# A change to a kernel

A Trainium2 kernel in raw Bass. Each change is traced through the code before it is run; then its result is given, and at the end why.

## The inputs

From the reference program:

~~~python
kernel_name = 'mk_audio_tower_d1_tok_audfeat512_r4_9bf9b0'
~~~

The reference program's inputs, by name, type and shape:

~~~text
x: float32 [32, 256, 64]
L0_tok_kernel: float32 [9, 64, 128]
L0_tok_bias: float32 [128]
L0_attn_in_proj_w: float32 [128, 644]
L0_attn_conv_w: float32 [384, 1, 4]
L0_attn_conv_b: float32 [384]
L0_attn_dt_bias: float32 [4]
L0_attn_A_log: float32 [4]
L0_attn_D_skip: float32 [4]
L0_attn_norm_w: float32 [256]
L0_attn_out_proj_w: float32 [256, 128]
L0_ffn_ln_in_g: float32 [128]
L0_ffn_ln_in_b: float32 [128]
L0_ffn_router_w: float32 [128, 16]
L0_ffn_router_b: float32 [16]
L0_ffn_ew1: float32 [16, 128, 512]
L0_ffn_eb1: float32 [16, 512]
L0_ffn_ew2: float32 [16, 512, 128]
L0_ffn_eb2: float32 [16, 128]
L0_ffn_sw1: float32 [128, 256]
L0_ffn_sb1: float32 [256]
L0_ffn_sw2: float32 [256, 128]
L0_ffn_sb2: float32 [128]
L0_ffn_ff_ln_g: float32 [128]
L0_ffn_ff_ln_b: float32 [128]
L0_ffn_ff_w1: float32 [128, 512]
L0_ffn_ff_b1: float32 [512]
L0_ffn_ff_w2: float32 [512, 128]
L0_ffn_ff_b2: float32 [128]
~~~

## The kernel

This version passes the check below. Parts that the changes do not touch are left out, as marked.

~~~python
import concourse.bass as bass
from concourse import mybir
from collections import namedtuple
from contextlib import ExitStack
Unit = namedtuple("Unit", "u n q")
def skewed(eng, body, units, turns=2):
    def unit(i, c):
        return Unit(turns * i + c, i + c // turns, c % turns)
    body(unit(0, 0), None, None)
    body(unit(0, 1), unit(0, 0), None)
    for c in range(turns):
        body(unit(0, c + 2), unit(0, c + 1), unit(0, c))
    rounds = (units - 2) // turns
    with eng.Fori(1, rounds) as i:
        for c in range(turns):
            body(unit(i, c + 2), unit(i, c + 1), unit(i, c))
    for c in range(rounds * turns, units - 2):
        body(unit(0, c + 2), unit(0, c + 1), unit(0, c))
    body(None, unit(0, units - 1), unit(0, units - 2))
    body(None, None, unit(0, units - 1))
def streamed(eng, step, units, turns=2):
    def unit(i, c):
        return Unit(turns * i + c, i + c // turns, c % turns)
    for c in range(turns):
        step(unit(0, c))
    with eng.Fori(1, units // turns) as i:
        for c in range(turns):
# ... lines 28 to 33 stand in the diff
def audio_tower(nc, x2, tok_kernel, tok_bias, in_proj, conv_w, conv_b, dt_bias, A_log, D_skip, norm_w,
                out_proj, ln_g, ln_b, router_w, router_b, ew1, eb1, ew2, eb2, sw1, sb1, sw2, sb2,
                ffg, ffb, fw1, fb1, fw2, fb2, out):
# ... lines 37 to 42 left out
    ds = bass.ds
    SEQS, LIN, CIN, TAPS = 32, 256, 64, 9
    L = LIN - TAPS + 1
    F = 128
    CH = L // 2
    UNITS = SEQS // 2
# ... lines 49 to 54 left out
    E, DH, DSH = 16, 512, 256
    NF = DH // 128
# ... lines 57 to 60 left out
    T = SEQS * L
    BLK = 128
    NBLK = (2 * T) // BLK + E
    NBLK += NBLK % 2
    SLOTS = NBLK * BLK
    CB = E + 1
# ... lines 67 to 73 stand in the diff
        def sb(name, shape, dt=fp32):
            return ctx.enter_context(nc.sbuf_tensor(name, shape, dt))
        def sem(name):
            return ctx.enter_context(nc.semaphore(name))
        ident = sb("ident", [128, 128])
# ... lines 79 to 93 left out
        lng = sb("lng", [128, 1])
        lnb = sb("lnb", [128, 1])
# ... lines 96 to 100 left out
        w_e2b = sb("w_e2b", [CB, F])
        fg = sb("fg", [128, 1])
        fbb = sb("fbb", [128, 1])
# ... lines 104 to 111 stand in the diff
        COMB = sb("COMB", [CH, NCH * CB])
        VAL = sb("VAL", [CH, 2, NCH])
        IDX = sb("IDX", [128, NCH, 2], i32)
        idx_st = [sb(f"idx_st{q}", [128, 8], i32) for q in range(2)]
        EOFF = sb("EOFF", [1, NBLK], i32)
        cumP = sb("cumP", [128, E])
        block_no = sb("block_no", [1, NBLK])
        rev_iota = sb("rev_iota", [128, E])
        st3 = sb("st3", [CH, 4, 6])
        mv3 = sb("mv3", [CH, 4, 2])
        ve3 = sb("ve3", [CH, 4])
# ... lines 123 to 129 stand in the diff
            n = 1
            for k in shape:
                n *= k
            v = arena[0:parts, pos[0]:pos[0] + n]
            pos[0] += n
            assert pos[0] <= ARENA, pos[0]
            if len(shape) == 2:
                v = v.rearrange("p (a b) -> p a b", b=shape[1])
            if len(shape) == 3:
                v = v.rearrange("p (a b c) -> p a b c", b=shape[1], c=shape[2])
            return v
        pos[0] = 0
# ... lines 142 to 146 left out
        small = take(CH, NCH)
        plus_half = take(CH, NCH)
# ... lines 149 to 157 stand in the diff
        assert pos[0] <= 14800
        pos[0] = 0
# ... lines 160 to 197 left out
        pos[0] = max(pos[0], 14800)
# ... lines 199 to 203 left out
        hnT = [take(128, 2, L + PADL) for _ in range(2)]
        pos[0] = 0
# ... lines 206 to 215 stand in the diff
        nmr = take(CH, NCH)
        v64 = [take(CH, NCH) for _ in range(4)]
# ... lines 218 to 223 left out
        sml_blocks = take(1, NBLK)
        assert pos[0] <= staging_at
        pos[0] = staging_at
# ... lines 227 to 230 left out
        pos[0] = staging_at
        pos[0] = 0
# ... lines 233 to 239 stand in the diff
        pos[0] = 0
        GY = [take(CH, 8, F) for _ in range(2)]
# ... lines 242 to 244 left out
        FH = take(128, NF, UT)
        rest = take(CH, 4 * F)
        h_st = take(CH, 4 * F)
        pos[0] = staging_at
        outb = [take(CH, 4 * F) for _ in range(2)]
        rest2 = take(CH, 4 * F)
        psum = ctx.enter_context(nc.psum_tensor("psum", [128, 8, 512], fp32))
        chain_count = {}
        def link(eng, counter, ins):
            chain_count[counter.name] = chain_count.get(counter.name, 0) + 1
            ins.then_inc(counter, 1)
            eng.wait_ge(counter, chain_count[counter.name])
        ld_x = sem("ld_x")
        ld_tok = sem("ld_tok")
        ld_ssm = sem("ld_ssm")
        ld_ffn = sem("ld_ffn")
        ld_experts = sem("ld_experts")
        zeros_ready = sem("zeros_ready")
        slots_zeroed = sem("slots_zeroed")
        pool_step = sem("pool_step")
        dve_step = sem("dve_step")
        pool_turns = sem("pool_turns")
        bands_ready = sem("bands_ready")
        squares_ready = sem("squares_ready")
        row_squares_ready = sem("row_squares_ready")
        windows_ready = sem("windows_ready")
# ... lines 271 to 278 stand in the diff
            @block.sync
            def _(sp):
                sp.dma_start(x_all, x2[:, 0:CIN].rearrange("(n p) c -> p n c", p=128)).then_inc(ld_x, 16)
                kw = tok_kernel.rearrange("k c f -> c k f")
                sp.dma_start(tokw[0:64, 0:5, :], kw[:, 0:TAPS:2, :]).then_inc(ld_tok, 16)
                sp.dma_start(tokw[64:128, 0:4, :], kw[:, 1:TAPS:2, :]).then_inc(ld_tok, 16)
                sp.dma_start(tokb[:, :], rows(tok_bias, CH)).then_inc(ld_tok, 16)
                for dst, src in ((w_in, in_proj), (cw, rows(conv_w, 128)), (cb[:, :], conv_b),
                                 (dtb[:, :], rows(dt_bias, CH)), (a_log[:, :], rows(A_log, CH)),
                                 (d_col[0:64, :], rows(D_skip[0:4:2], 64)),
                                 (d_col[64:128, :], rows(D_skip[1:4:2], 64)), (nw[:, :], norm_w),
                                 (w_out, out_proj.rearrange("(c p) f -> p c f", p=128))):
                    with nc.allow_non_contiguous_dma(reason="small vectors"):
                        sp.dma_start(dst, src).then_inc(ld_ssm, 16)
                for dst, src in ((lng[:, :], ln_g), (lnb[:, :], ln_b), (rw[:, :], router_w),
                                 (rb[:, :], rows(router_b, CH)), (w_s1[:, :], sw1), (b_s1[:, :], sb1),
                                 (w_s2[:, :, :], sw2.rearrange("(c p) f -> p c f", p=128)),
# ... lines 296 to 302 stand in the diff
                zr = x_slots.rearrange("(n p) f -> p n f", p=128)
# ... lines 304 to 314 stand in the diff
                nc.gpsimd.memset(zero_src[:, :, 0:F], 0.0).then_inc(zeros_ready, 1)
                nc.gpsimd.memset(zero_src[:, :, F:F + 1], NO_ROW).then_inc(zeros_ready, 1)
                nc.gpsimd.memset(minus_half[:, :], -0.5)
                nc.gpsimd.memset(plus_half, 0.5)
                nc.gpsimd.memset(euler[:, :], EXP1)
                nc.gpsimd.memset(eps_row[:, :], EPS)
# ... lines 321 to 327 stand in the diff
                nc.gpsimd.memset(diag2, 0.0)
                nc.gpsimd.memset(tri[:, :], 0.0)
                link(pool, pool_step, nc.gpsimd.iota(iota_i, pattern=[[-1, E]], base=E, channel_multiplier=0))
                nc.gpsimd.tensor_copy(rev_iota[:, :], iota_i)
                link(pool, pool_step, nc.gpsimd.iota(iota_b, pattern=[[1, NBLK]], base=0,
# ... lines 333 to 340 left out
                link(pool, pool_step, nc.gpsimd.affine_select(
                    out=ident[:, :], in_=ident[:, :], compare_op=ALU.not_equal, fill=1.0, base=0,
# ... lines 343 to 358 left out
                link(pool, pool_step, nc.gpsimd.tensor_tensor(a_neg[:, 0, :], euler[0:CH, 0:NH], a_log[:, :],
# ... lines 360 to 379 left out
            def _(dve):
                nc.vector.memset(hnT[0], 0.0)
                nc.vector.memset(keep[:, :], 1.0)
                link(dve, dve_step, nc.vector.memset(wait_carrier[:, :], 0.0))
# ... lines 384 to 386 left out
                nc.vector.tensor_reduce(sq, x_sq, AX.X, ALU.add).then_inc(row_squares_ready, 1)
# ... lines 388 to 390 left out
                    nc.vector.tensor_tensor(w_tap[:, k, :], w_in[:, DI:DI + 384], cwv[:, k, :], ALU.mult)
                for c in range(2):
# ... lines 393 to 407 stand in the diff
                                        0.0, None, ALU.max).then_inc(wsq_ready, 1)
                dve.wait_ge(wnorm_ready, 1)
                nc.vector.tensor_scalar(wmix, wnorm, 1.0, None, ALU.is_lt)
                link(dve, dve_step, nc.vector.tensor_scalar(small, wnorm, TOK_EPS, None, ALU.add))
                link(dve, dve_step, nc.vector.reciprocal(wsq, small))
                link(dve, dve_step, nc.vector.tensor_scalar(small, wmix, -1.0, 1.0, ALU.mult, ALU.add))
                link(dve, dve_step, nc.vector.tensor_tensor(wsq, wsq, small, ALU.mult))
                link(dve, dve_step, nc.vector.tensor_tensor(wsq, wsq, wmix, ALU.add))
                link(dve, dve_step, nc.vector.tensor_scalar(scale[:, :], wsq, LAM, None, ALU.mult))
        names = ("x_in0 x_in1 xT_psum xT_ready conv_done conv_scaled tanh_done biased h_ready "
# ... lines 418 to 421 left out
        s = {n: sem("a_" + n) for n in names.split()}
        S = namedtuple("S", s)(**s)
        x_in = (S.x_in0, S.x_in1)
        def stepper(eng, counter):
            at = [0]
            def begin(done):
                at[0] = done
            def step(ins):
                at[0] = at[0] + 1
                ins.then_inc(counter, 1)
                eng.wait_ge(counter, at[0])
            return begin, step
        bank_of = (2, 3, 2, 2, 3)
        with nc.Block() as block:
            x2t = x2.rearrange("(n p) c -> p n c", p=128)
            @block.sync
            def _(sp):
                def load(u):
                    later(sp, S.xT_psum, u.u - 1)
                    sp.dma_start(xin[u.q], x2t[:, ds(4 * u.u, 4), :]).then_inc(x_in[u.q], 16)
                streamed(sp, load, UNITS)
            @block.tensor
            def _(pe):
                def x_transposes(a):
                    pe.wait_ge(x_in[a.q], 16 * (a.n + 1))
                    later(pe, S.hnT_ready, a.u)
                    for j in range(4):
                        last = nc.tensor.transpose(psum[:, 0, j * 128:(j + 1) * 128], xin[a.q][:, j, :],
                                                   ident[:, :])
                    last.then_inc(S.xT_psum, 1)
# ... lines 452 to 561 left out
                def body(a, b, c):
                    if c: scores(c, 0)
                    if b: projection(b, 0)
                    if c: decays(c, 0)
                    if b: projection(b, 1)
                    if a: x_transposes(a)
                    if b: projection(b, 2); dt_projection(b)
                    if c: mix(c, 0)
                    if c: scores(c, 1); decays(c, 1)
                    if a: conv(a)
                    if b: projection(b, 3)
                    if c: mix(c, 1)
                    if b: x_rows(b); projection(b, 4)
                    if c: output(c)
                    if a: hn_transposes(a)
                skewed(pe, body, UNITS)
            @block.scalar
            def _(act):
                def x_copy(a):
                    act.wait_ge(S.xT_psum, a.u + 1)
                    later(act, S.conv_done, a.u)
                    nc.scalar.activation(xT, psum[:, 0, :], ACT.Copy).then_inc(S.xT_ready, 1)
# ... lines 584 to 587 left out
                def relu(a):
                    act.wait_ge(S.biased, a.u + 1)
                    nc.scalar.activation(Hb[:, ds(4 * F * a.u, 4 * F)], v_b, ACT.Relu).then_inc(S.h_ready, 1)
                def hnT_copy(a):
                    act.wait_ge(S.hnT_psum, a.u + 1)
                    later(act, S.ip_ready, 5 * (a.u - 1))
                    nc.scalar.activation(hnT[a.q][:, :, PADL:],
                                         psum[:, 0, 0:UT].rearrange("p (b t) -> p b t", b=2),
                                         ACT.Copy).then_inc(S.hnT_ready, 1)
                def silu(b, k):
# ... lines 598 to 601 left out
                    if k < 2:
                        nc.scalar.activation(Z[b.q][:, k, :], i, ACT.Silu).then_inc(S.ip_used, 1)
# ... lines 604 to 616 left out
                def body(a, b, c):
                    if b: silu(b, 0); silu(b, 1)
                    if a: x_copy(a)
                    if b: silu(b, 2)
                    if c: square(c, 0)
                    if a: tanh(a); relu(a)
                    if b: silu(b, 3)
                    if c: square(c, 1)
                    if b: silu(b, 4)
                    if a: hnT_copy(a)
# ... lines 627 to 661 left out
                def body(a, b, c):
                    if c: gate(c, 0)
                    if b: exp_of(b)
                    if a: add_bias(a)
                    if c: gate(c, 1)
                    if a:
                        own_begin(a.u + 2 * (b.u if b else 0))
                        pool.wait_ge(S.stats_ready, a.u + 1)
                        own(nc.gpsimd.tensor_tensor(ve, mv[:, :, 1], eps_row[0:CH, 0:4], ALU.add))
                        nc.gpsimd.tensor_tensor(rstd, ve, minus_half[0:CH, 0:4], ALU.pow)\
                            .then_inc(S.rstd_ready, 1)
                    if b: decay_of(b, (a.u + 1 if a else UNITS) + 2 * b.u)
                    if c: rr_of(c)
                skewed(pool, body, UNITS)
            @block.vector
            def _(dve):
# ... lines 678 to 703 left out
                def dt_first(b):
                    dve.wait_ge(S.pd_ready, b.u + 1)
                    ins = nc.vector.tensor_tensor(uu.rearrange("p (j h) -> p j h", h=NH),
# ... lines 707 to 812 left out
        B = namedtuple("B", names)(*[sem("b_" + n) for n in names.split()])
        with nc.Block() as block:
# ... lines 815 to 821 left out
            def _(dve):
# ... lines 823 to 840 left out
                def affine(b):
                    dve.wait_ge(B.xT_psum, b.u + 1)
# ... lines 843 to 852 left out
                def body(a, b, c):
                    if a: normed(a)
                    if b: affine(b)
                    if c: logits(c)
                skewed(dve, body, UNITS)
            @block.scalar
            def _(act):
                def body(a, b, c):
                    if a:
                        act.wait_ge(B.xnr_ready, a.u + 1)
                        nc.scalar.activation(XNR[:, ds(4 * F * a.u, 4 * F)],
                                             xnr[a.q].rearrange("p j f -> p (j f)"), ACT.Copy)\
                            .then_inc(B.xnr_used, 1)
                        for j in range(4):
                            h = Hb[:, ds(4 * F * a.u + j * F, F)]
                            nc.scalar.activation(h, h, ACT.Identity, scale=r1p[:, ds(4 * a.u + j, 1)],
                                                 bias=nmr[:, ds(4 * a.u + j, 1)])
                    if b:
                        act.wait_ge(B.hhT_ready, b.u + 1)
                        nc.scalar.activation(HHT[:, ds(512 * b.u, UT)], hhT[b.q], ACT.Copy)\
                            .then_inc(B.hhT_copied, 1)
                skewed(act, body, UNITS)
            @block.tensor
            def _(pe):
                def body(a, b, c):
                    if b:
                        pe.wait_ge(B.xnr_ready, b.u + 1)
                        later(pe, B.hhT_ready, b.u - 1)
                        for j in range(4):
                            last = nc.tensor.transpose(psum[:, b.q, j * CH:(j + 1) * CH], xnr[b.q][:, j, :],
                                                       ident[0:CH, 0:CH])
                        last.then_inc(B.xT_psum, 1)
                    if c:
                        pe.wait_ge(B.hhT_ready, c.u + 1)
                        later(pe, B.lg_ready, c.u - 1)
                        for j in range(4):
                            last = nc.tensor.matmul(psum[0:CH, 2 + c.q, j * E:(j + 1) * E],
                                                    hhT[c.q][:, j * CH:(j + 1) * CH], rw[:, :],
                                                    start=True, stop=True)
                        last.then_inc(B.lg_psum, 1)
                skewed(pe, body, UNITS)
        names = ("diff_ready exp_ready mask_ready ranks_ready pool_own lg2_ready")
        R = namedtuple("R", names)(*[sem("r_" + n) for n in names.split()])
        with nc.Block() as block:
# ... lines 897 to 918 left out
            def _(dve):
                def step(ins):
                    link(dve, dve_step, ins)
                V = nc.vector
                step(V.tensor_reduce(m1, LGg, AX.X, ALU.max))
                V.tensor_tensor(Dg, LGg, over_e(m1), ALU.subtract).then_inc(R.diff_ready, 1)
                step(V.tensor_tensor(Key, LGg, over_e(m1), ALU.is_equal))
                step(V.tensor_tensor(Key, Key, each_g(rev_iota[0:CH, :]), ALU.mult))
                step(V.tensor_reduce(k1, Key, AX.X, ALU.max))
                step(V.tensor_tensor(Oh1, each_g(rev_iota[0:CH, :]), over_e(k1), ALU.is_equal))
                step(V.scalar_tensor_tensor(Lg2, Oh1, -3.0e38, LGg, ALU.mult, ALU.add))
                step(V.tensor_reduce(m2, Lg2, AX.X, ALU.max))
                step(V.tensor_tensor(Key, Lg2, over_e(m2), ALU.is_equal))
                step(V.tensor_tensor(Key, Key, each_g(rev_iota[0:CH, :]), ALU.mult))
                step(V.tensor_reduce(k1, Key, AX.X, ALU.max))
# ... lines 934 to 936 left out
                step(V.tensor_reduce(rs, Ex, AX.X, ALU.add))
                step(V.reciprocal(rs, rs))
                step(V.tensor_tensor(Wk, Oh1, Ex, ALU.mult))
                step(V.tensor_reduce(e1, Wk, AX.X, ALU.add))
                step(V.tensor_tensor(VAL[:, 0, :], e1, rs, ALU.mult))
                step(V.tensor_tensor(Wk, Oh2, Ex, ALU.mult))
                step(V.tensor_reduce(e2, Wk, AX.X, ALU.add))
# ... lines 944 to 954 left out
                step(V.tensor_tensor(cnt, ends, prev, ALU.subtract))
                step(V.tensor_scalar(t0, cnt, (BLK - 1) / 2.0, 1.0 / BLK, ALU.add, ALU.mult))
# ... lines 957 to 959 left out
                step(V.tensor_tensor(t0, cumP[:, :], blocks, ALU.subtract))
                step(V.scalar_tensor_tensor(base, t0, float(BLK), prev, ALU.mult, ALU.subtract))
                step(V.tensor_tensor(CUMe, CUMe, TEe, ALU.subtract))
# ... lines 963 to 966 left out
                step(V.tensor_reduce(m1, Wk, AX.X, ALU.add))
                V.tensor_copy(IDX[0:CH, :, 0], m1)
                step(V.tensor_tensor(Key, Oh2, Lg2, ALU.mult))
                step(V.tensor_reduce(m2, Key, AX.X, ALU.add))
                V.tensor_copy(IDX[0:CH, :, 1], m2)
                blkE = arena[0:1, staging_at:staging_at + NBLK * E].rearrange("p (j e) -> p j e", e=E)
                blkN = sml_blocks
# ... lines 974 to 980 stand in the diff
        C = namedtuple("C", names)(*[sem("c_" + n) for n in names.split()])
        scattered = (C.scat0, C.scat1)
        staged = (C.st_ready0, C.st_ready1)
# ... lines 984 to 997 stand in the diff
                    nc.gpsimd.memset(x_st[q].rearrange("p j k f -> p (j k f)"), 0.0)\
                        .then_inc(staged[q], 1)
                last_slot = pool.to_reg(SLOTS - 1)
                def scatter(u):
                    pool.wait_ge(staged[u.q], u.n + 2)
                    pool.sem_inc(pool_turns)
# ... lines 1004 to 1010 left out
                streamed(pool, scatter, UNITS)
                for q in range(2):
                    pool.wait_ge(scattered[q], 16 * 8 * (UNITS // 2))
            @block.scalar
            def _(act):
                def stage(u):
                    if not isinstance(u.n, int) or u.n > 0:
                        act.wait_ge(scattered[u.q], 128 * u.n)
                    if isinstance(u.n, int) and u.n == 0:
                        act.wait_ge(staged[u.q], 1)
                        act.wait_ge(C.ids_ready, 1)
                    nc.scalar.activation(idx_st[u.q][:, :], IDX[:, ds(4 * u.u, 4), :]
                                         .rearrange("p j k -> p (j k)"), ACT.Copy)
                    nc.scalar.activation(x_st[u.q][0:CH, :, :, F].rearrange("p j k -> p (j k)"),
                                         row_ids[:, ds(8 * u.u, 8)], ACT.Copy)
                    for k in range(2):
                        last = nc.scalar.activation(x_st[u.q][0:CH, :, k, 0:F],
                                                    XNR[:, ds(4 * F * u.u, 4 * F)]
                                                    .rearrange("p (j f) -> p j f", f=F), ACT.Copy)
                    last.then_inc(staged[u.q], 1)
                def body(a, b, c):
                    if a: stage(a)
                    if b:
                        act.wait_ge(C.up_psum, b.u + 1)
                        later(act, C.down_psum, b.u)
                        for k in range(2):
                            last = nc.scalar.activation(SH[:, k, :], psum[:, k, 0:UT], ACT.Silu,
                                                        bias=b_s1[:, k:k + 1])
                        last.then_inc(C.up_used, 1)
                skewed(act, body, UNITS)
            @block.tensor
            def _(pe):
                def body(a, b, c):
                    if b:
                        later(pe, C.up_used, b.u)
                        for k in range(2):
                            last = nc.tensor.matmul(psum[:, k, 0:UT], w_s1[:, k * 128:(k + 1) * 128],
                                                    HHT[:, ds(512 * b.u, UT)], start=True, stop=True)
                        last.then_inc(C.up_psum, 1)
                        pe.wait_ge(C.comb_ready, b.u + 1)
                        later(pe, C.combT_ready, b.u)
                        for j in range(4):
                            last = nc.tensor.transpose(psum[0:CB, 2, j * CH:(j + 1) * CH], comb_st[:, j, :],
                                                       ident[0:CH, 0:CH])
                        last.then_inc(C.comb_psum, 1)
                        pe.wait_ge(C.up_used, b.u + 1)
                        pe.wait_ge(C.combT_ready, b.u + 1)
                        later(pe, C.moe_ready, b.u)
# ... lines 1059 to 1064 left out
                        last.then_inc(C.down_psum, 1)
                skewed(pe, body, UNITS)
            @block.vector
            def _(dve):
                def body(a, b, c):
                    if b:
                        later(dve, C.comb_psum, b.u)
                        nc.vector.tensor_copy(comb_st.rearrange("p j e -> p (j e)"),
                                              COMB[:, ds(4 * CB * b.u, 4 * CB)]).then_inc(C.comb_ready, 1)
                        dve.wait_ge(C.comb_psum, b.u + 1)
                        later(dve, C.down_psum, b.u)
                        nc.vector.tensor_copy(combT, psum[0:CB, 2, 0:UT]).then_inc(C.combT_ready, 1)
                    if c:
                        dve.wait_ge(C.down_psum, c.u + 1)
# ... lines 1079 to 1085 stand in the diff
        y_stored = (X.yst0, X.yst1, X.yst2, X.yst3)
        with nc.Block() as block:
            @block.sync
            def _(sp):
                def load(t):
                    later(sp, X.xT_psum, t.u - 3)
                    later(sp, X.row_ready, t.u - 3)
                    sp.dma_start(xb[t.q], x_slots[ds(BLK * t.u, BLK), :]).then_inc(x_here[t.q], 16)
                streamed(sp, load, NBLK, 4)
# ... lines 1095 to 1126 stand in the diff
                        last.then_inc(X.down_psum, 1)
                skewed(pe, body, NBLK, 4)
            @block.scalar
            def _(act):
# ... lines 1131 to 1143 stand in the diff
            def _(pool):
                last_row = pool.to_reg(CH * 2 * NCH - 1)
                def scatter(t):
                    pool.wait_ge(X.yo_ready, t.u + 1)
                    pool.sem_inc(pool_turns)
                    nc.gpsimd.indirect_dma_start(
                        out=y_tokens, out_offset=bass.IndirectOffsetOnAxis(ap=y_row[t.q], axis=0),
                        in_=YO[t.q], in_offset=None, bounds_check=last_row, oob_is_err=False)\
                        .then_inc(y_stored[t.q], 16)
                streamed(pool, scatter, NBLK, 4)
                for q in range(4):
# ... lines 1155 to 1173 stand in the diff
        y_here = (D.y0, D.y1)
        stored = (D.st0, D.st1)
        with nc.Block() as block:
            outv = out.rearrange("(g p) f -> p g f", p=CH)
            @block.sync
            def _(sp):
                yv = y_tokens.rearrange("(p r) f -> p r f", p=CH)
                def load(u):
                    later(sp, D.mixed, u.u - 1)
                    for p0, p1 in ((0, 112), (112, CH)):
                        sp.dma_start(GY[u.q][p0:p1, :, :], yv[p0:p1, ds(8 * u.u, 8), :])\
                          .then_inc(y_here[u.q], 16)
                def store(u):
                    sp.wait_ge(D.out_ready, u.u + 1)
                    for p0, p1 in ((0, 112), (112, CH)):
# ... lines 1189 to 1198 stand in the diff
            def _(pool):
                own_begin, own = stepper(pool, D.own)
                def body(a, b, c):
                    if a:
                        pool.wait_ge(D.ve_ready, a.u + 1)
                        nc.gpsimd.tensor_tensor(rs3[:, :], ve3[:, :], minus_half[0:CH, 0:4], ALU.pow)\
                            .then_inc(D.rs_ready, 1)
                    if b:
                        pool.wait_ge(D.mixed, b.u + 1)
                        pool.wait_ge(D.h_ready, b.u + 1)
                        later(pool, D.out_ready, b.u)
                        own_begin(b.u)
                        own(nc.gpsimd.tensor_tensor(rest2, h_st, mo[b.q].rearrange("p j f -> p (j f)"), ALU.add))
                        nc.gpsimd.tensor_tensor(rest.rearrange("p (j f) -> p j f", f=F),
                                                rest2.rearrange("p (j f) -> p j f", f=F),
                                                b_f2[:, :].unsqueeze(1).broadcast_to([CH, 4, F]), ALU.add)\
                            .then_inc(D.rest_ready, 1)
                skewed(pool, body, UNITS)
            @block.vector
            def _(dve):
                step_begin, step = stepper(dve, D.dve_own)
                def mixture(a):
                    dve.wait_ge(y_here[a.q], 32 * (a.n + 1))
                    later(dve, D.rest_ready, a.u - 1)
                    for j in range(4):
                        last = nc.vector.scalar_tensor_tensor(
                            mo[a.q][:, j, :], GY[a.q][:, 2 * j, :], VAL[:, 0, ds(4 * a.u + j, 1)],
                            MOE[:, ds(512 * a.u + j * F, F)], ALU.mult, ALU.add)
                    step(last)
                    for j in range(4):
                        last = nc.vector.scalar_tensor_tensor(
                            mo[a.q][:, j, :], GY[a.q][:, 2 * j + 1, :], VAL[:, 1, ds(4 * a.u + j, 1)],
# ... lines 1231 to 1242 left out
                def norm(a):
                    dve.wait_ge(D.rs_ready, a.u + 1)
                    later(dve, D.fhT_psum, a.u)
                    for j in range(4):
                        last = nc.vector.tensor_scalar(fh[:, j, :], mo[a.q][:, j, :], mv3[:, j, 0:1],
                                                       rs3[:, j:j + 1], ALU.subtract, ALU.mult)
# ... lines 1249 to 1254 left out
                def final(c):
                    dve.wait_ge(D.down_psum, c.u + 1)
# ... lines 1257 to 1260 left out
                def body(a, b, c):
                    if b: affine(b)
                    if a:
                        step_begin(3 * a.u)
                        mixture(a)
                        norm(a)
                    if c: final(c)
                skewed(dve, body, UNITS)
            @block.tensor
            def _(pe):
                def body(a, b, c):
                    if b:
                        pe.wait_ge(D.fh_ready, b.u + 1)
                        later(pe, D.fhT_ready, b.u)
                        for j in range(4):
                            last = nc.tensor.transpose(psum[:, 0, j * CH:(j + 1) * CH], fh[:, j, :],
                                                       ident[0:CH, 0:CH])
                        last.then_inc(D.fhT_psum, 1)
                    if c:
                        pe.wait_ge(D.up_used, 4 * c.u + 4)
                        later(pe, D.out_ready, c.u)
                        for j in range(4):
                            for k in range(NF):
                                last = nc.tensor.matmul(psum[0:CH, 5, j * F:(j + 1) * F],
                                                        FH[:, k, j * CH:(j + 1) * CH], w_f2[:, k, :],
                                                        start=(k == 0), stop=(k == NF - 1))
                        last.then_inc(D.down_psum, 1)
                    if b:
                        pe.wait_ge(D.fhT_ready, b.u + 1)
                        for k in range(NF):
                            nc.tensor.matmul(psum[:, 1 + k, 0:UT], w_f1[:, k * 128:(k + 1) * 128], fhT,
                                             start=True, stop=True).then_inc(D.up_psum, 1)
                skewed(pe, body, UNITS)
            @block.scalar
            def _(act):
                def body(a, b, c):
                    if b:
                        later(act, D.rest_ready, b.u)
                        nc.scalar.activation(h_st, Hb[:, ds(4 * F * b.u, 4 * F)], ACT.Copy)\
                            .then_inc(D.h_ready, 1)
                        for k in range(NF):
                            act.wait_ge(D.up_psum, 4 * b.u + k + 1)
                            if k == 0:
                                later(act, D.down_psum, b.u)
                            nc.scalar.activation(FH[:, k, :], psum[:, 1 + k, 0:UT], ACT.Silu,
                                                 bias=b_f1[:, k:k + 1]).then_inc(D.up_used, 1)
                skewed(act, body, UNITS)
def kernel(**inputs):
# ... lines 1309 to 1313 left out
    def cols(v, n):
        return v.reshape(n, 128).T
    arrays = {
# ... lines 1317 to 1319 left out
        "conv_b": cols(w["L0_attn_conv_b"], 3), "dt_bias": w["L0_attn_dt_bias"],
        "A_log": w["L0_attn_A_log"], "D_skip": w["L0_attn_D_skip"],
# ... lines 1322 to 1328 stand in the diff
        "fb2": w["L0_ffn_ff_b2"],
    }
    arrays = {"in_" + k: np.ascontiguousarray(v) for k, v in arrays.items()}
    nc = bacc.Bacc("TRN2", target_bir_lowering=False, num_devices=1)
    fp32 = mybir.dt.float32
    args = [nc.dram_tensor(k, v.shape, fp32, kind="ExternalInput").ap() for k, v in arrays.items()]
    out = nc.dram_tensor("out_tokens", (32 * 248, 128), fp32, kind="ExternalOutput").ap()
# ... lines 1336 to 1338 left out
~~~

## The check

Each version is built for the chip and then run in the instruction-level simulator with its race detector on. The run must end, and the outputs must be finite and agree with the reference within bounds. A version can fail by a data race, a semaphore race, a deadlock, NaN or inf, wrong values, a read of memory that it has not written, or a refusal by the build. The simulator fills memory that was never written with NaN and refuses most reads of bytes that still belong to an earlier tile.

## Change 1, to the kernel above

~~~diff
--- before.py
+++ after.py
@@ -28,6 +28,24 @@
             step(unit(i, c))
     for c in range(units // turns * turns, units):
         step(unit(0, c))
+def ahead(eng, front, back, units, lead, turns=2):
+    def unit(i, c):
+        return Unit(turns * i + c, i + c // turns, c % turns)
+    for c in range(lead):
+        front(unit(0, c))
+    steps = units - lead
+    for c in range(turns):
+        front(unit(0, c + lead))
+        back(unit(0, c))
+    with eng.Fori(1, steps // turns) as i:
+        for c in range(turns):
+            front(unit(i, c + lead))
+            back(unit(i, c))
+    for c in range(steps // turns * turns, steps):
+        front(unit(0, c + lead))
+        back(unit(0, c))
+    for c in range(steps, units):
+        back(unit(0, c))
 def later(eng, counter, value):
     if not isinstance(value, int) or value > 0:
         eng.wait_ge(counter, value)
@@ -67,7 +85,6 @@
     NO_ROW = float(1 << 20)
     EXP1 = 2.718281828459045
     x_slots = nc.dram_tensor("x_slots", (SLOTS, F + 1), fp32, kind="Internal").ap()
-    bias_parts = nc.dram_tensor("bias_parts", (3, E, DH), bf16, kind="Internal").ap()
     y_tokens = nc.dram_tensor("y_tokens", (CH * 2 * NCH, F), fp32, kind="Internal").ap()
     ctx = ExitStack()
     with ctx:
@@ -104,8 +121,7 @@
         w_f1 = sb("w_f1", [128, DH])
         b_f1 = sb("b_f1", [128, NF])
         w_f2 = sb("w_f2", [128, NF, F])
-        bias3 = sb("bias3", [3, E * DH], bf16)
-        ones3 = sb("ones3", [3, BLK], bf16)
+        b_e1 = sb("b_e1", [128, E * NF])
         tri = sb("tri", [CH, CH], bf16)
         ones_sq = sb("ones_sq", [CH, 128], bf16)
         MV = sb("MV", [CH, NCH, 2])
@@ -123,7 +139,7 @@
         rs3 = sb("rs3", [CH, 4])
         b_f2 = sb("b_f2", [CH, F])
         Hb = sb("Hb", [CH, NCH * F])
-        ARENA = 36400
+        ARENA = 36600
         arena = sb("arena", [128, ARENA])
         pos = [0]
         def take(parts, *shape):
@@ -149,9 +165,6 @@
         wmix = take(CH, NCH)
         band = take(128, 4, CH)
         cw = take(128, 384 * KC)
-        b_e1 = take(E, DH)
-        b_e1f = take(E, DH)
-        b_part = take(E, 3, DH // 2).bitcast(bf16)
         zero_src = take(128, 10, F + 1)
         iota_i = take(128, E).bitcast(i32)
         iota_b = take(1, NBLK).bitcast(i32)
@@ -206,10 +219,12 @@
         XNR = take(CH, NCH * F)
         HHT = take(128, UNITS * 512)
         MOE = HHT[0:CH, :]
-        w1 = take(128, E * DH)
-        w2 = take(128, E * DH)
+        after_phase_a = pos[0]
+        EW = DH + NF
+        w1 = take(128, E * EW)
+        w2 = take(128, E * EW)
         staging_at = pos[0]
-        pos[0] = staging_at - 2 * E * DH
+        pos[0] = after_phase_a
         LG = take(CH, NCH * E)
         r12 = take(CH, NCH)
         r1p = take(CH, NCH)
@@ -233,7 +248,7 @@
         xb = [take(128, F + 1) for _ in range(4)]
         y_row = [take(128, 1).bitcast(i32) for _ in range(4)]
         hT = [take(128, F) for _ in range(2)]
-        EH = [take(128, DH) for _ in range(2)]
+        w1_blk = [take(128, EW) for _ in range(4)]
         EHT = [take(128, DH) for _ in range(2)]
         YO = [take(128, F) for _ in range(4)]
         assert pos[0] <= NCH * F
@@ -271,8 +286,6 @@
         wsq_ready = sem("wsq_ready")
         wnorm_ready = sem("wnorm_ready")
         a_ready = sem("a_ready")
-        biases_split = sem("biases_split")
-        bias3_ready = sem("bias3_ready")
         def rows(v, parts):
             return v.rearrange("(a n) -> a n", a=1).partition_broadcast(parts) if len(v.shape) == 1 else v
         with nc.Block() as block:
@@ -296,7 +309,7 @@
                                  (w_e2b[0:E, :], eb2), (w_e2b[E:CB, :], rows(sb2, 1)), (fg[:, :], ffg),
                                  (fbb[:, :], ffb), (w_f1[:, :], fw1), (b_f1[:, :], fb1),
                                  (w_f2[:, :, :], fw2.rearrange("(c p) f -> p c f", p=128)),
-                                 (b_f2[:, :], rows(fb2, CH)), (b_e1, eb1)):
+                                 (b_f2[:, :], rows(fb2, CH)), (b_e1[:, :], eb1)):
                     with nc.allow_non_contiguous_dma(reason="small vectors"):
                         sp.dma_start(dst, src).then_inc(ld_ffn, 16)
                 sp.wait_ge(zeros_ready, 2)
@@ -304,11 +317,6 @@
                 for n in range(0, NBLK, 10):
                     sp.dma_start(zr[:, n:n + 10, :], zero_src)\
                       .then_inc(slots_zeroed, 16)
-                sp.wait_ge(biases_split, 3)
-                sp.dma_start(bias_parts.rearrange("k e h -> e k h"), b_part).then_inc(bias3_ready, 16)
-                sp.wait_ge(bias3_ready, 16)
-                sp.dma_start(bias3[:, :], bias_parts.rearrange("k e h -> k (e h)")).then_inc(bias3_ready, 16)
-                sp.wait_ge(bias3_ready, 32)
                 sp.wait_ge(slots_zeroed, 16 * (NBLK // 10))
             @block.gpsimd
             def _(pool):
@@ -321,7 +329,6 @@
                 nc.gpsimd.memset(ones_col[:, :], 1.0)
                 nc.gpsimd.memset(IDX[:, :, :], 1 << 20)
                 nc.gpsimd.memset(COMB[:, :], 0.25)
-                nc.gpsimd.memset(ones3[:, :], 1.0)
                 nc.gpsimd.memset(ones_sq[:, :], 1.0)
                 nc.gpsimd.memset(band, 1.0)
                 nc.gpsimd.memset(ident[:, :], 0.0)
@@ -393,15 +400,6 @@
                     nc.vector.tensor_scalar(w_out[:, c, :], w_out[:, c, :], nw[:, c:c + 1], None, ALU.mult)
                 dve.wait_ge(ld_ffn, 16 * 16)
                 nc.vector.tensor_scalar(w_s2[:, :, :], w_s2[:, :, :], 0.25, None, ALU.mult)
-                nc.vector.tensor_copy(b_part[:, 0, :], b_e1).then_inc(biases_split, 1)
-                dve.wait_ge(biases_split, 1)
-                link(dve, dve_step, nc.vector.tensor_tensor(b_e1f, b_e1, b_part[:, 0, :],
-                                                            ALU.subtract))
-                nc.vector.tensor_copy(b_part[:, 1, :], b_e1f).then_inc(biases_split, 1)
-                dve.wait_ge(biases_split, 2)
-                link(dve, dve_step, nc.vector.tensor_tensor(b_e1, b_e1f, b_part[:, 1, :],
-                                                            ALU.subtract))
-                nc.vector.tensor_copy(b_part[:, 2, :], b_e1).then_inc(biases_split, 1)
                 dve.wait_ge(windows_ready, 1)
                 nc.vector.tensor_scalar(wsq.rearrange("p (b c) -> p c b", c=2),
                                         psum[0:CH, 0, 0:NCH].rearrange("p (c b) -> p c b", c=2),
@@ -974,7 +972,7 @@
                 step(V.tensor_tensor(blkE, cumP[0:1, :].unsqueeze(1).broadcast_to([1, NBLK, E]),
                                      block_no[:, :].unsqueeze(2).broadcast_to([1, NBLK, E]), ALU.is_le))
                 step(V.tensor_reduce(blkN, blkE, AX.X, ALU.add))
-                step(V.tensor_scalar(blkN, blkN, float(E - 1), float(DH), ALU.min, ALU.mult))
+                step(V.tensor_scalar(blkN, blkN, float(E - 1), float(EW), ALU.min, ALU.mult))
                 V.tensor_copy(EOFF[:, :], blkN)
         names = ("st_ready0 st_ready1 scat0 scat1 wload up_psum up_used comb_ready comb_psum combT_ready "
                  "down_psum moe_ready ids_ready")
@@ -984,14 +982,17 @@
         with nc.Block() as block:
             @block.sync
             def _(sp):
-                sp.dma_start(w1.rearrange("p (e h) -> p e h", e=E),
+                sp.dma_start(w1.rearrange("p (e h) -> p e h", e=E)[:, :, 0:DH],
                              ew1.rearrange("e d h -> d e h")).then_inc(C.wload, 16)
-                sp.dma_start(w2.rearrange("p (g d) -> p g d", d=F),
-                             ew2.rearrange("e (c p) d -> p (e c) d", p=128)).then_inc(C.wload, 16)
-                sp.wait_ge(C.wload, 32)
+                for e in range(E):
+                    sp.dma_start(w2[:, e * EW:e * EW + DH].rearrange("p (c d) -> p c d", d=F),
+                                 ew2[e].rearrange("(c p) d -> p c d", p=128)).then_inc(C.wload, 16)
+                sp.wait_ge(C.wload, 16 * (E + 1))
             @block.gpsimd
             def _(pool):
                 assert 2 * NCH <= F
+                nc.gpsimd.tensor_copy(w1.rearrange("p (e h) -> p e h", e=E)[:, :, DH:EW],
+                                      b_e1[:, :].rearrange("p (e k) -> p e k", e=E))
                 nc.gpsimd.iota(row_ids[:, 0:2 * NCH], pattern=[[1, 2 * NCH]], base=0,
                                channel_multiplier=2 * NCH).then_inc(C.ids_ready, 1)
                 for q in range(2):
@@ -1079,7 +1080,7 @@
                         nc.vector.tensor_copy(MOE[:, ds(512 * c.u, 512)], psum[0:CH, 3, :])\
                             .then_inc(C.moe_ready, 1)
                 skewed(dve, body, UNITS)
-        names = ("xb0 xb1 xb2 xb3 xT_psum hT_ready up_psum eh_ready ehT_psum ehT_ready down_psum yo_ready "
+        names = ("xb0 xb1 xb2 xb3 xT_psum hT_ready w1_ready up_psum eh_ready down_psum yo_ready "
                  "row_ready yst0 yst1 yst2 yst3")
         X = namedtuple("X", names)(*[sem("x_" + n) for n in names.split()])
         x_here = (X.xb0, X.xb1, X.xb2, X.xb3)
@@ -1095,32 +1096,26 @@
             @block.tensor
             def _(pe):
                 def body(a, b, c):
+                    if b:
+                        pe.wait_ge(X.w1_ready, b.u + 1)
+                        pe.wait_ge(X.hT_ready, b.u + 1)
+                        later(pe, X.eh_ready, b.u - 1)
+                        for k in range(NF):
+                            last = nc.tensor.matmul(psum[:, 2 + b.q % 2, k * 128:(k + 1) * 128],
+                                                    w1_blk[b.q][:, k * 128:(k + 1) * 128], hT[b.q % 2],
+                                                    start=True, stop=True)
+                        last.then_inc(X.up_psum, 1)
                     if a:
                         pe.wait_ge(x_here[a.q], 16 * (a.n + 1))
                         later(pe, X.hT_ready, a.u - 1)
                         nc.tensor.transpose(psum[:, a.q % 2, 0:BLK], xb[a.q][:, 0:F], ident[:, :])\
                             .then_inc(X.xT_psum, 1)
                     if c:
+                        at = pe.value_load(EOFF[0:1, ds(c.u, 1)], min_val=0, max_val=(E - 1) * EW)
                         pe.wait_ge(X.eh_ready, c.u + 1)
-                        later(pe, X.ehT_ready, c.u - 1)
-                        for k in range(NF):
-                            last = nc.tensor.transpose(psum[:, 4 + c.q % 2, k * 128:(k + 1) * 128],
-                                                       EH[c.q % 2][:, k * 128:(k + 1) * 128], ident[:, :])
-                        last.then_inc(X.ehT_psum, 1)
-                    if b:
-                        at = pe.value_load(EOFF[0:1, ds(b.u, 1)], min_val=0, max_val=(E - 1) * DH)
-                        pe.wait_ge(X.hT_ready, b.u + 1)
-                        later(pe, X.eh_ready, b.u - 1)
-                        o = psum[:, 2 + b.q % 2, :]
-                        nc.tensor.matmul(o, hT[b.q % 2], w1[:, ds(at, DH)], start=True, stop=False)
-                        nc.tensor.matmul(o, ones3[:, :], bias3[:, ds(at, DH)], start=False, stop=True)\
-                            .then_inc(X.up_psum, 1)
-                    if c:
-                        at = pe.value_load(EOFF[0:1, ds(c.u, 1)], min_val=0, max_val=(E - 1) * DH)
-                        pe.wait_ge(X.ehT_ready, c.u + 1)
                         later(pe, X.yo_ready, c.u - 1)
                         for k in range(NF):
-                            last = nc.tensor.matmul(psum[:, 6 + c.q % 2, 0:F],
+                            last = nc.tensor.matmul(psum[:, 4 + c.q % 2, 0:F],
                                                     EHT[c.q % 2][:, k * 128:(k + 1) * 128],
                                                     w2[:, ds(at + k * F, F)], start=(k == 0),
                                                     stop=(k == NF - 1))
@@ -1131,13 +1126,16 @@
                 def body(a, b, c):
                     if b:
                         act.wait_ge(X.up_psum, b.u + 1)
-                        later(act, X.ehT_psum, b.u - 1)
-                        nc.scalar.activation(EH[b.q % 2], psum[:, 2 + b.q % 2, :], ACT.Silu)\
-                            .then_inc(X.eh_ready, 1)
+                        later(act, X.down_psum, b.u - 1)
+                        for k in range(NF):
+                            last = nc.scalar.activation(EHT[b.q % 2][:, k * 128:(k + 1) * 128],
+                                                        psum[:, 2 + b.q % 2, k * 128:(k + 1) * 128],
+                                                        ACT.Silu, bias=w1_blk[b.q][:, DH + k:DH + k + 1])
+                        last.then_inc(X.eh_ready, 1)
                     if c:
                         act.wait_ge(X.down_psum, c.u + 1)
                         later(act, y_stored[c.q], 16 * c.n)
-                        nc.scalar.activation(YO[c.q], psum[:, 6 + c.q % 2, 0:F], ACT.Copy)\
+                        nc.scalar.activation(YO[c.q], psum[:, 4 + c.q % 2, 0:F], ACT.Copy)\
                             .then_inc(X.yo_ready, 1)
                 skewed(act, body, NBLK, 4)
             @block.gpsimd
@@ -1155,19 +1153,17 @@
                     pool.wait_ge(y_stored[q], 16 * (NBLK // 4))
             @block.vector
             def _(dve):
-                def body(a, b, c):
-                    if a:
-                        dve.wait_ge(X.xT_psum, a.u + 1)
-                        later(dve, X.up_psum, a.u - 1)
-                        nc.vector.tensor_scalar(hT[a.q % 2], psum[:, a.q % 2, 0:BLK], lng[:, 0:1],
-                                                lnb[:, 0:1], ALU.mult, ALU.add).then_inc(X.hT_ready, 1)
-                        later(dve, y_stored[a.q], 16 * a.n)
-                        nc.vector.tensor_copy(y_row[a.q], xb[a.q][:, F:F + 1]).then_inc(X.row_ready, 1)
-                    if c:
-                        dve.wait_ge(X.ehT_psum, c.u + 1)
-                        later(dve, X.down_psum, c.u - 1)
-                        nc.vector.tensor_copy(EHT[c.q % 2], psum[:, 4 + c.q % 2, :]).then_inc(X.ehT_ready, 1)
-                skewed(dve, body, NBLK, 4)
+                def prepare(t):
+                    at = dve.value_load(EOFF[0:1, ds(t.u, 1)], min_val=0, max_val=(E - 1) * EW)
+                    later(dve, X.eh_ready, t.u - 3)
+                    nc.vector.tensor_copy(w1_blk[t.q], w1[:, ds(at, EW)]).then_inc(X.w1_ready, 1)
+                    dve.wait_ge(X.xT_psum, t.u + 1)
+                    later(dve, X.up_psum, t.u - 1)
+                    nc.vector.tensor_scalar(hT[t.q % 2], psum[:, t.q % 2, 0:BLK], lng[:, 0:1],
+                                            lnb[:, 0:1], ALU.mult, ALU.add).then_inc(X.hT_ready, 1)
+                    later(dve, y_stored[t.q], 16 * t.n)
+                    nc.vector.tensor_copy(y_row[t.q], xb[t.q][:, F:F + 1]).then_inc(X.row_ready, 1)
+                streamed(dve, prepare, NBLK, 4)
         names = ("y0 y1 h_ready mixed ve_ready rs_ready fh_ready fhT_psum fhT_ready "
                  "up_psum up_used down_psum rest_ready out_ready st0 st1 own dve_own")
         D = namedtuple("D", names)(*[sem("d_" + n) for n in names.split()])
@@ -1189,10 +1185,7 @@
                         sp.dma_start(outv[p0:p1, ds(4 * u.u, 4), :],
                                      outb[u.q][p0:p1, :].rearrange("p (j f) -> p j f", f=F))\
                           .then_inc(stored[u.q], 16)
-                def body(a, b, c):
-                    if a: load(a)
-                    if c: store(c)
-                skewed(sp, body, UNITS)
+                ahead(sp, load, store, UNITS, 3)
                 for q in range(2):
                     sp.wait_ge(stored[q], 32 * (UNITS // 2))
             @block.gpsimd
@@ -1322,7 +1315,7 @@
         "norm_w": cols(w["L0_attn_norm_w"], 2), "out_proj": w["L0_attn_out_proj_w"],
         "ln_g": cols(w["L0_ffn_ln_in_g"], 1), "ln_b": cols(w["L0_ffn_ln_in_b"], 1),
         "router_w": w["L0_ffn_router_w"], "router_b": w["L0_ffn_router_b"],
-        "ew1": w["L0_ffn_ew1"], "eb1": w["L0_ffn_eb1"], "ew2": w["L0_ffn_ew2"], "eb2": w["L0_ffn_eb2"],
+        "ew1": w["L0_ffn_ew1"], "eb1": cols(w["L0_ffn_eb1"], 64), "ew2": w["L0_ffn_ew2"], "eb2": w["L0_ffn_eb2"],
         "sw1": w["L0_ffn_sw1"], "sb1": cols(w["L0_ffn_sb1"], 2), "sw2": w["L0_ffn_sw2"],
         "sb2": w["L0_ffn_sb2"], "ffg": cols(w["L0_ffn_ff_ln_g"], 1), "ffb": cols(w["L0_ffn_ff_ln_b"], 1),
         "fw1": w["L0_ffn_ff_w1"], "fb1": cols(w["L0_ffn_ff_b1"], 4), "fw2": w["L0_ffn_ff_w2"],
~~~

### Trace

**Step 1. Inventory, in diff order.**
- `ahead` is added: `front` runs `lead` units before `back`.
- DRAM `bias_parts`, SBUF `bias3` and `ones3` are dropped. `b_e1` becomes an SBUF tensor [128, 64].
- ARENA goes from 36400 to 36600. The phase-0 views `b_e1`, `b_e1f`, `b_part` go.
- `EW = DH + NF` = 516. `w1`, `w2` become [128, 8256]; `pos` returns to `after_phase_a`.
- `EH` is replaced by four `w1_blk` of 516.
- `biases_split` and `bias3_ready` go with their SP and Vector code. The `b_e1` load stays in the `ld_ffn` list.
- `EOFF` is scaled by EW. Weight loads use stride EW, and `wload` is awaited at 272. Pool copies biases into `w1`.
- In X, up-projection comes out transposed, `ehT` stages go, down moves to banks 4/5, and `w1_ready` is new. Vector uses `streamed(prepare)`.
- In D, SP uses `ahead(..., 3)`. The host uses `cols(eb1, 64)`.

**Step 2. Space.** `w1` and `w2` together grow by 2·16·4 = 128 words, so `staging_at` moves by 128. ARENA gains 200, which covers every user placed from `staging_at`. In bytes per partition: +800 arena, +256 `b_e1`, −16384 `bias3`, −256 `ones3`; the total shrinks. `after_phase_a` equals the old `staging_at - 2*E*DH`, so `LG` and its followers start where they did and have 128 more words below `staging_at`. X views: 4·129 + 4·1 + 2·128 + 4·516 + 2·512 + 4·128 = 4376, under `NCH * F` = 8192. Space fits.

**Step 3. Phase 0 after the removals.** Does the `ld_ffn` count still match? Before the diff's lines stand 7 pairs (`lng` to `w_s2`); then come `w_e2b` twice, `fg`, `fbb`, `w_f1`, `b_f1`, `w_f2`, `b_f2`, `b_e1`: 9. That is 16 DMAs against `dve.wait_ge(ld_ffn, 16 * 16)`. Removed SP waits guarded only the bias round trip; `slots_zeroed` remains at 16·14 for NBLK = 140. The removed Vector links counted through `chain_count`, which is rebuilt from the links that remain. The next Vector instruction waits on `windows_ready` and reads PSUM, not `w_s2`. Views before `b_e1` keep their offsets; `zero_src` and the iotas move down and stay below 14800.

**Step 4. Bias layout.** eb1 is 16×512, reshaped to 64×128 and transposed: column 4e+k, row p holds eb1[e, 128k+p]. Pool copies `"p (e k)"` into `w1[..., DH:EW]`, so column 516e+512+k holds it. The load writes columns 516e..516e+511, disjoint from Pool's. `b_e1` is covered by the phase-0 wait before the block ended. The copy itself has no increment; is it finished before X? The preceding block ends with an equally plain `V.tensor_copy(EOFF...)` whose result X reads, but that alone is no proof. Here Pool also waits later in the same block for `scattered` at 16·8·8, reached through DMAs and ACT work started after the iota, and then comes the block boundary. Pool's next instructions touch other bytes, so the Trainium skill's GPSIMD warning about cores running apart does not bite.

**Step 5. Weight loads.** `w2[:, e*EW : e*EW+DH]` as (c d) receives ew2[e, 128c+p, d]. The DMAs are 1 + 16 = 17, and SP awaits 16·17 = 272, the full sum only, so no partial count is relied on. The four spare columns of each expert in `w2` stay unwritten. Are they read? The widest read is `ds(at + 3*128, 128)`, ending at at+512: no. `w1[:, ds(at, EW)]` reads columns written by load and Pool. Top at = 15·516 = 7740; 7740+516 = 8256, the end. `EOFF` = min(n,15)·516 is exact in fp32 and matches `max_val`.

**Step 6. X arithmetic.** Up: stationary `w1_blk` [d, 128 h], moving `hT` [d, 128 tokens], giving [h, tokens] in bank 2+b%2, columns 128k. Four `start=True` groups share the bank, but each is a single matmul, so clearing bits loses no sum. Silu takes bias `w1_blk[:, DH+k]`, per h, [128,1]. Down: `EHT` [h, tokens] against `w2` [h, F] gives [tokens, F], accumulated over k in bank 4+c%2 with one open group. Values agree with the old form, with an unsplit fp32 bias.

**Step 7. X hazards.** Unit t:
- `w1_blk[t.q]` last used at t−4 by PE and by ACT's bias. `later(dve, X.eh_ready, t.u - 3)` means ACT t−4 finished, and ACT followed `up_psum`. At t=4 it waits for 1; at t=139 for 136.
- ACT reads the bias after `up_psum` b+1, which follows `w1_ready` b+1.
- `hT[t%2]`: `up_psum` ≥ t−1 covers up(t−2). Bank t%2: PE awaits `hT_ready` ≥ a−1.
- Bank 2+b%2: `eh_ready` ≥ b−1. `EHT[b%2]`: `down_psum` ≥ b−1. Bank 4+c%2: `yo_ready` ≥ c−1.
- `y_row[t.q]`: `y_stored` ≥ 16·t.n covers scatter t−4. `YO` keeps the same wait. `xb` is freed by `xT_psum` and `row_ready` ≥ t−3.
No PSUM bank is touched by two engines at once under these waits.

**Step 8. Does X deadlock, since PE now puts b before a?** PE turn 0: transpose 0. Turn 1: up(0) needs prepare(0), which needs `xT_psum` 1: done. Turn 2: up(1) needs prepare(1), transpose 1 issued in turn 1; transpose 2; down(0) needs ACT eh(0). Middle turn i: up(i−1) needs prepare(i−1), which needs transpose i−1 (turn i−1), up(i−3), eh(i−5), scatter(i−5). The scatter needs down(i−5), PE turn i−3. ACT eh(i−1) needs down(i−3), PE turn i−1. All point backwards. Last: `streamed` runs i=1..34 for units 4..139; `skewed` covers 136 units of loop and prologue turns, 2 tail turns, then the drain. Units match.

**Step 9. Register loads on Vector.** `EOFF` was written in R and block C lies between. The index `ds(t.u, 1)` stays within 140. Vector now has four live loads per loop trip; PE drops from eight to four.

**Step 10. D with lead 3.** `steps` = 13. Prologue loads 0,1,2; then load 3, store 0; load 4, store 1; Fori i=1..5 gives loads 5..14, stores 2..11; then load 15, store 12; then stores 13,14,15. `unit` gives load u+3 the buffer (u+3)%2 and the matching n.
Can load(u+3) overwrite `GY` early? It awaits `mixed` ≥ u+2, so mixture(u+1), the previous user, is complete. The same wait keeps `y_here` increments apart.
Can it block store(u) in a cycle? mixture(u+1) needs `rest_ready` ≥ u, hence rest(u−1), hence `out_ready` ≥ u−1, hence final(u−2). The wait inside `final` on `stored` is left out; with two `outb` buffers its reuse concerns store(u−4), already issued. PE down(u−2) and fhT(u) likewise lean only on earlier finals. No cycle.

**Step 11. Weighing.** No fault was found. The riskiest new access is Vector's overwrite of `w1_blk[t.q]` while ACT may still read its bias columns; `later(dve, X.eh_ready, t.u - 3)` closes it. Next is the longer load lead in D, closed by `later(sp, D.mixed, u.u - 1)`. The forecast is that this version will pass.

Verdict before the run: it passes the check (chance of passing: 88 in 100).

### Result

The version failed with a data race.

~~~text
RaceCondition: Single-core race (core 0)
READ(arena) without proper synchronization with prior op WRITE(arena) which is DVE instruction #1712, but this READ is only synchronized with DVE instructions through #1711.
Prior Instruction I-4720 : DVE TensorCopy wait:S[x_yst3]>=R[DVE_tmp_4631] out=[dt.int32@arena_set+519:[[36600, 128], [1, 1]]] in=[dt.float32@arena_set+515:[[36600, 128], [1, 1]]]  update:S[x_row_ready]++1
Current Instruction I-4507 :  PL DMACopy out=[dt.float32@y_tokens_set:[[128, 15872], [1, 128]]] in=[dt.float32@arena_set+4248:[[36600, 128], [1, 128]], dt.int32@arena_set+519:[[36600, 128], [1, 1]], R[Pool_val_15871_4467]] queue=qPoolDynamic mode=Copy oob_is_err=False cce_op=AluOpType.bypass single_packet=False ant_dge_precooked=False  update:S[x_yst3]+=16
~~~

## Trying a fix

Vector's TensorCopy #1712 writes `y_row[3]` (word 516+3 = 519); Pool's scatter reads it, along with `YO[3]` at word 4248, ordered only through #1711. Pool waits for `yo_ready` alone. That leads through down, `eh_ready` and up to `w1_ready` and `hT_ready` of unit t, both signalled before the row copy. For t up to 138, PE's up(t+1) precedes down(t) and awaits `w1_ready` t+2, which follows that copy. Unit 139, slot 3, has no successor: the drain turn runs down(139) with nothing behind Vector's last instruction. The removed `ehT_ready` stage followed `row_ready` in Vector's order and covered it. The repair must order each scatter after its own row copy. A wait in `scatter` states this for every unit and leaves Vector's order alone.

~~~diff
--- before.py
+++ after.py
@@ -1144,4 +1144,5 @@
                 def scatter(t):
                     pool.wait_ge(X.yo_ready, t.u + 1)
+                    pool.wait_ge(X.row_ready, t.u + 1)
                     pool.sem_inc(pool_turns)
                     nc.gpsimd.indirect_dma_start(
~~~

`row_ready` rises once per unit on Vector, so t+1 counts exactly the copy that the scatter reads; later increments follow the counted ones. The copy of unit t waits only for the scatter of t-4, issued earlier by Pool, so no cycle arises, and no space changes. The fault sat at the last unit of X, so block X otherwise looks clean. The remaining risk is block D, with `ahead` and lead 3, or a numeric mismatch. Chance of passing: 90 in 100.

The patched version passed the check.

The run confirms that the wait on `row_ready` removes the race and that nothing behind it fails the check, block D's lead of 3 included; the patched version was not run on a chip. The patch cures the fault: the wait counts the copy that the scatter reads. Up to unit 138 it restates an order that already held, so no overlap or part of the change is given up.

## Why change 1 failed

Engines order each other only through semaphores, as the Trainium skill's architecture page says. An increment covers Vector's work up to its own instruction, not the next one. Before the change the removed transpose stage gave every unit, the last included, a Vector increment behind its row copy.

On a chip nothing orders the two either: copy 139 awaits scatter 135, and so does ACT's write of `YO[3]` for unit 139 (`later(act, y_stored[c.q], 16 * c.n)`), so the window is narrow, but no semaphore closes it and stale offsets are not excluded. Block 139 is always padding (at most 139 blocks fill), so results change only if block 135 holds real rows.

The trace in hindsight. Step 7 went wrong. It closed `y_row[t.q]` with "`y_stored` ≥ 16·t.n covers scatter t−4". That is only the side of reuse; the read of the fresh value by scatter t was never traced, and `X.row_ready` was waited on by SP alone.

Step 8 noted only the deadlock side of PE's new order. Following scatter(139) backwards would have ended just before its copy, because the drain turn `body(None, None, unit(0, units - 1))` has no up(140) to bring in a later `w1_ready` wait.

Step 11 therefore named the wrong access as the riskiest. The lead in D, which it ranked next, passed in the patched version. The space totals of step 2 and the DMA counts of steps 3 and 5 hold on recount.

To carry over. When a change removes a pipeline stage, list what its semaphore ordered indirectly, and for each buffer read by another engine trace fresh write to read as well as reuse. Do this for the last unit too, where no later unit's wait can stand in.
